# A change to a kernel

A Trainium2 kernel in raw Bass. Each change is traced through the code before it is run; then its result is given, and at the end why.

## The inputs

The reference program's inputs, by name, type and shape:

~~~text
x: float32 [3125, 128]
src: int32 [53125]
dst: int32 [53125]
edge_attr_32: float32 [53125, 32]
L0_gnn_We: float32 [32, 128]
L0_gnn_be: float32 [128]
L0_gnn_Ws: float32 [128, 128]
L0_gnn_bs: float32 [128]
L0_gnn_Wd: float32 [128, 128]
L0_gnn_bd: float32 [128]
L0_gnn_T1: float32 [128, 128]
L0_gnn_tb1: float32 [128]
L0_gnn_T2: float32 [128, 128]
L0_gnn_tb2: float32 [128]
L0_gnn_Wpd: float32 [128, 128]
L0_gnn_bpd: float32 [128]
L0_gnn_Wpe: float32 [128, 128]
L0_gnn_bpe: float32 [128]
L0_gnn_P1: float32 [128, 128]
L0_gnn_pb1: float32 [128]
L0_gnn_P2: float32 [128, 128]
L0_gnn_pb2: float32 [128]
L0_gnn_P3: float32 [128, 128]
L0_gnn_pb3: float32 [128]
~~~

## The kernel

This version passes the check below.

~~~python
from contextlib import ExitStack
import concourse.bass as bass
from concourse import mybir
F32 = mybir.dt.float32
I32 = mybir.dt.int32
ALU = mybir.AluOpType
ACT = mybir.ActivationFunctionType
AX = mybir.AxisListType
P = 128
NODES, EDGES, EDIM = 3125, 53125, 32
TILES = 4
GROUPS = 4
GROUP = TILES * P
STEPS = -(-EDGES // (GROUPS * GROUP))
NG = STEPS * GROUPS
SHIFT = 30
WIN = 96
SLAB = GROUPS * SHIFT
SPAN = SLAB - SHIFT + WIN
LEFT = NG // 2 * SHIFT + WIN // 2 - (NG + 1) * GROUP * NODES // (2 * EDGES)
SLABS = STEPS + 1
SLOPE = 0.2
EPS = 1e-5
CHUNK = 512
PEEL = 3
TCHUNKS = -(-NODES // P)
TBANKS = -(-TCHUNKS // 4)
TROWS = TCHUNKS * P
LAST = SHIFT * (NG - 1)
OUT_ROWS = LAST + WIN
COLS = max(OUT_ROWS, LEFT + TROWS)
END = SLAB - SHIFT
NCH = -(-OUT_ROWS // CHUNK)
assert NODES + LEFT < OUT_ROWS
W_NAMES = ["WsT", "T1", "WdT", "T2T", "Wpe", "Wpd", "P1", "P2", "P3"]
W_FIRST = 2
B_NAMES = ["be", "bs", "bd", "tb2", "bpd", "bpe", "pb1", "pb2"]
def gnn_resnorm(nc, x, xT, srcT, dstT, eT, weights, WeT, bcols, brows, out):
    with ExitStack() as ctx:
        def sb(name, shape, dt=F32):
            return ctx.enter_context(nc.sbuf_tensor(name, shape, dt))
        def psum(name, shape):
            return ctx.enter_context(nc.psum_tensor(name, shape, F32))
        def sem(name):
            return ctx.enter_context(nc.semaphore(name))
        table_src = nc.dram_tensor("table_src", (TROWS, P), F32, kind="Internal").ap()
        table_dst = nc.dram_tensor("table_dst", (TROWS, P), F32, kind="Internal").ap()
        w_sb = sb("w_sb", [P, len(W_NAMES), P])
        wet_sb = sb("wet_sb", [P, EDIM])
        bc_sb = sb("bc_sb", [P, len(B_NAMES)])
        br_sb = sb("br_sb", [1, 2, P])
        xt_sb = sb("xt_sb", [P, COLS])
        tab = sb("tab", [P, TCHUNKS, P])
        dst_i = sb("dst_i", [P, NG * TILES], I32)
        dst_f = sb("dst_f", [P, NG * TILES])
        rel = sb("rel", [P, NG, TILES])
        base_f = sb("base_f", [P, NG])
        bad = sb("bad", [P, NG * TILES])
        badsum = sb("badsum", [P, 1])
        flag = sb("flag", [1, 1], I32)
        iota_f = sb("iota_f", [P, WIN])
        ident = sb("ident", [P, P])
        ones = sb("ones", [P, P])
        bsum = sb("bsum", [P, 2])
        bias = sb("bias", [P, 2, 3])
        w_neg = sb("w_neg", [P, 3, P])
        eps_sb = sb("eps_sb", [P, 1])
        w_src = sb("w_src", [P, P])
        w_dst = sb("w_dst", [P, P])
        w_msg = sb("w_msg", [P, P])
        c_rows = sb("c_rows", [P, P])
        deg_w = sb("deg_w", [P, P])
        idx = sb("idx", [P, 2, 2 * TILES], I32)
        xg = sb("xg", [P, GROUPS, GROUP])
        xgt = sb("xgt", [P, 2, GROUP])
        xspan = sb("xspan", [P, SPAN])
        oh = sb("oh", [P, GROUPS, TILES, WIN])
        ohsum = sb("ohsum", [P, GROUPS, WIN])
        lhs = sb("lhs", [P, GROUPS, GROUP])
        rhs = sb("rhs", [P, GROUPS, P])
        h_pre = sb("h_pre", [P, GROUP])
        h_sb = sb("h_sb", [P, 2, GROUP])
        acc = sb("acc", [P, 2, SPAN])
        slab = sb("slab", [P, 2, 2, SLAB])
        xslab = sb("xslab", [P, 2, SLAB])
        hid = sb("hid", [P, 2, 3, 2, SLAB])
        stats = sb("stats", [SLAB, 2, 6])
        mv = sb("mv", [SLAB, 2, 2])
        sd = sb("sd", [SLAB, 2])
        rstd = sb("rstd", [SLAB, 2])
        y_raw = sb("y_raw", [SLAB, 2, P])
        y_sb = sb("y_sb", [SLAB, 2, P])
        gsrc = sb("gsrc", [P, TILES], I32)
        gdst_i = sb("gdst_i", [P, TILES], I32)
        gdst = sb("gdst", [P, TILES])
        gpre = sb("gpre", [P, 2, P])
        goh = sb("goh", [P, CHUNK])
        giota = sb("giota", [P, CHUNK])
        full = sb("full", [P, 2, NCH * CHUNK])
        ps_t = psum("ps_t", [P, 4, GROUP])
        ps_h = psum("ps_h", [P, 2, GROUP])
        ps_m = psum("ps_m", [P, GROUP])
        ps_l = psum("ps_l", [P, GROUP])
        WINDOWS, TURNED, OHT = 0, 1, 2
        wfirst_in, wrest_in, b_in, dst_in = (sem(k) for k in ("wfirst_in", "wrest_in", "b_in", "dst_in"))
        xt_in = [sem(f"xt_in{k}") for k in range((TBANKS + 1) // 2)]
        iota_done, ident_zero, ident_done = sem("iota_done"), sem("ident_zero"), sem("ident_done")
        ones_done, acc_clear, bias_sum, bias_done = sem("ones_done"), sem("acc_clear"), sem("bias_sum"), sem("bias_done")
        wsrc_mm, wsrc_copied, c_mm, c_copied = sem("wsrc_mm"), sem("wsrc_copied"), sem("c_mm"), sem("c_copied")
        rest_mm, rest_copied, neg_done = sem("rest_mm"), sem("rest_copied"), sem("neg_done")
        ts_mm, ts_copied, ts_stored = sem("ts_mm"), sem("ts_copied"), sem("ts_stored")
        rel_step, bad_done, flag_mm, flag_done = sem("rel_step"), sem("bad_done"), sem("flag_mm"), sem("flag_done")
        idx_in = [sem(f"idx_in{h}") for h in range(2)]
        e_in = [sem(f"e_in{h}") for h in range(2)]
        gathered = [sem(f"gathered{g}") for g in range(GROUPS)]
        x_turned, x_copied = sem("x_turned"), sem("x_copied")
        span_ready, win_mm, win_ready = sem("span_ready"), sem("win_mm"), sem("win_ready")
        oh_ready, oh_turned, oht_ready, ohsum_ready = sem("oh_ready"), sem("oh_turned"), sem("oht_ready"), sem("ohsum_ready")
        pre_done, pre_added, h_ready = sem("pre_done"), sem("pre_added"), sem("h_ready")
        seg_done, acc_added, acc_moved = sem("seg_done"), sem("acc_added"), sem("acc_moved")
        slab_ready, xslab_ready, layer_mm, layer_act, stats_done, var_done, sd_done, rstd_done, y_ready, y_out = (
            [sem(f"{k}{lane}") for lane in range(2)] for k in (
                "slab_ready", "xslab_ready", "layer_mm", "layer_act", "stats_done", "var_done", "sd_done",
                "rstd_done", "y_ready", "y_out"))
        g_td_mm, g_td_copied, g_td_stored = sem("g_td_mm"), sem("g_td_copied"), sem("g_td_stored")
        g_in, g_dst, g_gath, g_pre = sem("g_in"), sem("g_dst"), sem("g_gath"), sem("g_pre")
        g_added, g_h, g_oh, g_mm, g_acc, g_clear, g_iota = (
            sem(k) for k in ("g_added", "g_h", "g_oh", "g_mm", "g_acc", "g_clear", "g_iota"))
        def W(name):
            return w_sb[:, W_NAMES.index(name), :]
        def B(name, n=1):
            k = B_NAMES.index(name)
            return bc_sb[:, k:k + n]
        def wait(eng, s, value):
            if not isinstance(value, int) or value > 0:
                eng.wait_ge(s, value)
        def after(i, g):
            return (i, g + 1) if g + 1 < GROUPS else (i + 1, 0)
        def chunks(b):
            return range(b * 4, min(b * 4 + 4, TCHUNKS))
        def store_bank(eng, table, b):
            c = slice(chunks(b).start, chunks(b).stop)
            return eng.dma_start(table[c.start * P:c.stop * P, :].rearrange("(c p) f -> p c f", p=P), tab[:, c, :])
        def xt_chunk(c):
            return xt_sb[:, LEFT + c * P:LEFT + (c + 1) * P]
        block = ctx.enter_context(nc.Block())
        @block.sync
        def _(sp):
            def load_idx(i, half):
                for g in (2 * half, 2 * half + 1):
                    wait(sp, gathered[g], 16 * TILES * i)
                c = (i * (GROUPS * TILES)) + half * 2 * TILES
                sp.dma_start(idx[:, half, :], srcT[:, bass.ds(c, 2 * TILES)]).then_inc(idx_in[half], 16)
            def load_e(i, half):
                wait(sp, pre_done, (i - 1) * GROUPS + 2 * half + 2)
                sp.dma_start(lhs[WIN:P, 2 * half:2 * half + 2, :],
                             eT[bass.ds(i * GROUPS + 2 * half, 2)].rearrange("n k c -> k n c")).then_inc(e_in[half], 16)
            def step(i):
                for half in range(2):
                    load_idx(i, half)
                    load_e(i, half)
            load_idx(0, 0)
            sp.dma_start(w_sb[:, 0:W_FIRST, :], weights[:, 0:W_FIRST, :]).then_inc(wfirst_in, 16)
            load_idx(0, 1)
            edges_of_xt = [0] + [LEFT + (k + 1) * 8 * P for k in range(len(xt_in) - 1)] + [COLS]
            for k in range(len(xt_in)):
                c = slice(edges_of_xt[k], edges_of_xt[k + 1])
                sp.dma_start(xt_sb[:, c], xT[:, c]).then_inc(xt_in[k], 16)
            load_e(0, 0)
            load_e(0, 1)
            for b in range(TBANKS):
                sp.wait_ge(ts_copied, b + 1)
                store_bank(sp, table_src, b).then_inc(ts_stored, 16)
            for i in range(1, PEEL):
                step(i)
            with sp.Fori(PEEL, STEPS) as i:
                step(i)
            sp.wait_ge(flag_done, 1)
            wrong = sp.value_load(flag[0:1, 0:1], min_val=0, max_val=NG * GROUP)
            with sp.If(wrong > 0):
                for b in range(TBANKS):
                    sp.wait_ge(g_td_copied, b + 1)
                    store_bank(sp, table_dst, b).then_inc(g_td_stored, 16)
                def general_group(n):
                    wait(sp, g_mm, n * (TILES * NCH))
                    sp.dma_start(gsrc[:, :], srcT[:, bass.ds(n * TILES, TILES)]).then_inc(g_in, 16)
                    sp.dma_start(lhs[WIN:P, 0, :], eT[n]).then_inc(g_in, 16)
                general_group(0)
                with sp.Fori(1, NG) as n:
                    general_group(n)
        @block.gpsimd
        def _(pool):
            bound, nothing = pool.alloc_register("bound"), pool.alloc_register("nothing")
            pool.reg_mov(nothing, 0)
            def gather(i, g, table):
                n = i * GROUPS + g
                wait(pool, pre_added, n - GROUPS + 1)
                if g % 2 == 0:
                    pool.wait_ge(idx_in[g // 2], (i + 1) * 16)
                pool.reg_add(bound, nothing, NODES - 1)
                for j in range(TILES):
                    col = (g % 2) * TILES + j
                    pool.indirect_dma_start(
                        out=xg[:, g, j * P:(j + 1) * P], out_offset=None, in_=table[:, :],
                        in_offset=bass.IndirectOffsetOnAxis(ap=idx[:, g // 2, col:col + 1], axis=0),
                        bounds_check=bound, oob_is_err=True).then_inc(gathered[g], 16)
            pool.memset(ident[:, :], 0.0).then_inc(ident_zero, 1)
            pool.iota(iota_f[:, :], [[1, WIN]], base=0, channel_multiplier=0,
                      allow_small_or_imprecise_dtypes=True).then_inc(iota_done, 1)
            pool.iota(base_f[:, :], [[SHIFT, NG]], base=0, channel_multiplier=0,
                      allow_small_or_imprecise_dtypes=True).then_inc(iota_done, 1)
            pool.wait_ge(ident_zero, 1)
            pool.affine_select(out=ident[:, :], in_=ident[:, :], compare_op=ALU.not_equal, fill=1.0,
                               base=0, pattern=[[-1, P]], channel_multiplier=1).then_inc(ident_done, 1)
            for g in range(GROUPS):
                gather(0, g, x)
            pool.wait_ge(ts_stored, 16 * TBANKS)
            for i in range(1, PEEL):
                for g in range(GROUPS):
                    gather(i, g, table_src)
            with pool.Fori(PEEL, STEPS) as i:
                for g in range(GROUPS):
                    gather(i, g, table_src)
            pool.wait_ge(flag_done, 1)
            wrong = pool.value_load(flag[0:1, 0:1], min_val=0, max_val=NG * GROUP)
            with pool.If(wrong > 0):
                pool.iota(giota[:, :], [[1, CHUNK]], base=0, channel_multiplier=0,
                          allow_small_or_imprecise_dtypes=True).then_inc(g_iota, 1)
                pool.wait_ge(g_td_stored, 16 * TBANKS)
                def general_gathers(n):
                    pool.wait_ge(g_in, (n + 1) * 32)
                    pool.wait_ge(g_dst, (n + 1) * 2)
                    wait(pool, g_h, n * TILES)
                    pool.reg_add(bound, nothing, TROWS - 1)
                    for side, table, index in ((0, table_src, gsrc), (1, table_dst, gdst_i)):
                        for j in range(TILES):
                            pool.indirect_dma_start(
                                out=xg[:, side, j * P:(j + 1) * P], out_offset=None, in_=table[:, :],
                                in_offset=bass.IndirectOffsetOnAxis(ap=index[:, j:j + 1], axis=0),
                                bounds_check=bound, oob_is_err=True).then_inc(g_gath, 16)
                general_gathers(0)
                with pool.Fori(1, NG) as n:
                    general_gathers(n)
        @block.tensor
        def _(pe):
            pe.wait_ge(wfirst_in, 16)
            pe.matmul(ps_m[:, 0:P], W("WsT"), W("T1"), start=True, stop=True).then_inc(wsrc_mm, 1)
            pe.wait_ge(wsrc_copied, 1)
            for b in range(TBANKS):
                pe.wait_ge(xt_in[b // 2], 16)
                wait(pe, ts_copied, b - 3)
                for c in chunks(b):
                    mm = pe.matmul(ps_t[:, b % 4, (c % 4) * P:(c % 4 + 1) * P], xt_chunk(c), w_src[:, :],
                                   start=True, stop=True)
                mm.then_inc(ts_mm, 1)
                if b == 0:
                    pe.wait_ge(b_in, 48)
                    pe.wait_ge(bias_sum, 2)
                    pe.wait_ge(ones_done, 1)
                    pe.matmul(ps_h[:, 0, 0:P], bsum[:, 1:2].to_broadcast([P, P]), W("T1"), start=True, stop=False)
                    pe.matmul(ps_h[:, 0, 0:P], ones[0:1, :], br_sb[0:1, 0, :], start=False, stop=True).then_inc(c_mm, 1)
                if b == 4:
                    pe.wait_ge(wrest_in, 16)
                    pe.matmul(ps_h[:, 1, P:2 * P], W("WdT"), W("T1"), start=True, stop=True)
                    pe.matmul(ps_h[:, 1, 2 * P:3 * P], W("T2T"), W("Wpe"), start=True, stop=True)
                    pe.matmul(ps_h[:, 1, 3 * P:4 * P], B("tb2").to_broadcast([P, P]), W("Wpe"), start=True, stop=True)
                    pe.matmul(ps_h[WIN:P, 1, 0:P], wet_sb[:, :], W("T1"), start=True, stop=True).then_inc(rest_mm, 1)
            pe.wait_ge(c_copied, 1)
            pe.wait_ge(rest_copied, 1)
            pe.wait_ge(ident_done, 1)
            pe.wait_ge(ts_copied, TBANKS)
            def windows(i):
                pe.wait_ge(span_ready, i + 1)
                wait(pe, win_ready, i)
                for g in range(GROUPS):
                    mm = pe.matmul(ps_t[0:WIN, WINDOWS, g * P:(g + 1) * P], xspan[:, g * SHIFT:g * SHIFT + WIN],
                                   w_dst[:, :], start=True, stop=True)
                mm.then_inc(win_mm, 1)
            def turn_one_hots(i, g):
                n = i * GROUPS + g
                pe.wait_ge(oh_ready, n + 1)
                wait(pe, oht_ready, n - 1)
                for j in range(TILES):
                    mm = pe.transpose(ps_t[0:WIN, OHT + g % 2, j * P:(j + 1) * P], oh[:, g, j, :], ident[:, :])
                mm.then_inc(oh_turned, 1)
            def turn(g):
                pe.wait_ge(gathered[g], 16 * TILES)
                wait(pe, x_copied, g)
                for j in range(TILES):
                    c = slice(j * P, (j + 1) * P)
                    mm = pe.transpose(ps_t[:, TURNED, c], xg[:, g, c], ident[:, :])
                mm.then_inc(x_turned, 1)
            def pre(i, g):
                n = i * GROUPS + g
                pe.wait_ge(oht_ready, n + 1)
                pe.wait_ge(win_ready, i + 1)
                pe.wait_ge(e_in[g // 2], (i + 1) * 16)
                wait(pe, pre_added, n - 1)
                x_rows = isinstance(i, int) and i == 0
                if x_rows:
                    pe.wait_ge(x_copied, g + 1)
                for j in range(TILES):
                    c = slice(j * P, (j + 1) * P)
                    mm = pe.matmul(ps_h[:, g % 2, c], lhs[:, g, c], rhs[:, g, :], start=True, stop=not x_rows)
                    if x_rows:
                        mm = pe.matmul(ps_h[:, g % 2, c], xgt[:, g % 2, c], w_src[:, :], start=False, stop=True)
                mm.then_inc(pre_done, 1)
            def seg(i, g):
                n = i * GROUPS + g
                pe.wait_ge(oh_ready, n + 1)
                wait(pe, acc_added, n)
                pe.wait_ge(h_ready, n + 1)
                for j in range(TILES):
                    mm = pe.matmul(ps_m[:, 0:WIN], h_sb[:, g % 2, j * P:(j + 1) * P], oh[:, g, j, :],
                                   start=(j == 0), stop=(j == TILES - 1))
                mm.then_inc(seg_done, 1)
            def layer(s, k, width=SLAB, lane=0):
                bank = ps_t[:, WINDOWS, :] if lane else ps_l[:, :]
                o = bank[:, 0:width]
                if k == 0:
                    wait(pe, var_done[lane], s)
                    pe.wait_ge(xslab_ready[lane], s + 1)
                    pe.wait_ge(slab_ready[lane], s + 1)
                    pe.matmul(o, W("Wpd"), xslab[:, lane, 0:width], start=True, stop=False)
                    pe.matmul(o, deg_w[:, :], slab[:, lane, 1, 0:width], start=False, stop=False)
                    pe.matmul(o, w_msg[:, :], slab[:, lane, 0, 0:width], start=False, stop=True).then_inc(layer_mm[lane], 1)
                elif k < 3:
                    pe.wait_ge(layer_act[lane], s * 3 + k)
                    pe.matmul(o, W(f"P{k}"), hid[:, lane, k - 1, 0, 0:width], start=True, stop=False)
                    pe.matmul(o, w_neg[:, k - 1, :], hid[:, lane, k - 1, 1, 0:width],
                              start=False, stop=True).then_inc(layer_mm[lane], 1)
                else:
                    o = bank[0:width, 0:P]
                    pe.wait_ge(layer_act[lane], s * 3 + 3)
                    pe.matmul(o, ones[0:1, 0:width], br_sb[0:1, 1, :], start=True, stop=False)
                    pe.matmul(o, xslab[:, lane, 0:width], ident[:, :], start=False, stop=False)
                    pe.matmul(o, hid[:, lane, 2, 0, 0:width], W("P3"), start=False, stop=False)
                    pe.matmul(o, hid[:, lane, 2, 1, 0:width], w_neg[:, 2, :], start=False, stop=True).then_inc(layer_mm[lane], 1)
            def step(i, k, last=False):
                for g in range(GROUPS):
                    if k == 0:
                        turn(g)
                    else:
                        pre(i, g)
                    if not (last and g == GROUPS - 1):
                        if g == GROUPS - 1:
                            windows(i + 1)
                        turn_one_hots(*after(i, g))
                    if k == 0:
                        pre(i, g)
                    if g >= 2 and k >= 1:
                        layer(i - 1, 2 * (g - 2))
                    if g >= 1:
                        seg(i, g - 1)
                    elif k >= 1:
                        seg(i - 1, GROUPS - 1)
                    if g >= 2 and k >= 1:
                        layer(i - 1, 2 * (g - 2) + 1)
            windows(0)
            turn_one_hots(0, 0)
            step(0, 0)
            pe.wait_ge(neg_done, 1)
            for i in range(1, PEEL):
                step(i, i)
            pe.wait_ge(bad_done, 1)
            pe.matmul(ps_t[0:1, TURNED, 0:1], badsum[:, :], ones[:, 0:1], start=True, stop=True).then_inc(flag_mm, 1)
            with pe.Fori(PEEL, STEPS - 1) as i:
                step(i, PEEL)
            step(STEPS - 1, PEEL, True)
            layer(STEPS - 1, 0, END)
            layer(STEPS - 1, 1, END)
            seg(STEPS - 1, GROUPS - 1)
            layer(STEPS - 1, 2, END)
            layer(0, 0, WIN, 1)
            layer(STEPS - 1, 3, END)
            for k in range(1, 4):
                layer(0, k, WIN, 1)
            pe.wait_ge(flag_done, 1)
            wrong = pe.value_load(flag[0:1, 0:1], min_val=0, max_val=NG * GROUP)
            with pe.If(wrong > 0):
                for b in range(TBANKS):
                    wait(pe, g_td_copied, b - 1)
                    for c in chunks(b):
                        mm = pe.matmul(ps_t[:, b % 2, (c % 4) * P:(c % 4 + 1) * P], xt_chunk(c), w_dst[:, :],
                                       start=True, stop=True)
                    mm.then_inc(g_td_mm, 1)
                pe.wait_ge(g_td_copied, TBANKS)
                def general_group(n):
                    pe.wait_ge(g_in, (n + 1) * 32)
                    for j in range(TILES):
                        m = n * TILES + j
                        wait(pe, g_h, m)
                        pe.matmul(ps_h[:, 0, 0:P], lhs[WIN:P, 0, j * P:(j + 1) * P], rhs[WIN:P, 0, :],
                                  start=True, stop=True).then_inc(g_pre, 1)
                        pe.wait_ge(g_h, m + 1)
                        for c in range(NCH):
                            q = m * NCH + c
                            wait(pe, g_acc, q)
                            pe.wait_ge(g_oh, q + 1)
                            pe.matmul(ps_t[:, 0, :], h_sb[:, 0, 0:P], goh[:, :], start=True, stop=True).then_inc(g_mm, 1)
                general_group(0)
                with pe.Fori(1, NG) as n:
                    general_group(n)
                with pe.Fori(0, STEPS) as s:
                    for k in range(4):
                        layer(s + STEPS, k)
                for k in range(4):
                    layer(2 * STEPS, k, WIN)
        @block.scalar
        def _(act):
            act.dma_start(dst_i[:, :], dstT).then_inc(dst_in, 16)
            act.dma_start(bc_sb[:, :], bcols).then_inc(b_in, 16)
            act.dma_start(br_sb[:, :, :], brows).then_inc(b_in, 16)
            act.dma_start(wet_sb[:, :], WeT).then_inc(b_in, 16)
            act.dma_start(w_sb[:, W_FIRST:, :], weights[:, W_FIRST:, :]).then_inc(wrest_in, 16)
            def copy_span(i):
                wait(act, win_mm, i)
                act.activation(xspan[:, :], xt_sb[:, bass.ds(i * SLAB, SPAN)], ACT.Copy).then_inc(span_ready, 1)
            def copy_windows(i):
                act.wait_ge(win_mm, i + 1)
                wait(act, pre_done, i * GROUPS)
                act.activation(rhs[0:WIN, :, :].rearrange("w g f -> w (g f)"), ps_t[0:WIN, WINDOWS, :],
                               ACT.Copy).then_inc(win_ready, 1)
            def copy_one_hots(i, g):
                n = i * GROUPS + g
                act.wait_ge(oh_turned, n + 1)
                wait(act, pre_done, n - GROUPS + 1)
                act.activation(lhs[0:WIN, g, :], ps_t[0:WIN, OHT + g % 2, :], ACT.Copy).then_inc(oht_ready, 1)
            def copy_turned(g):
                act.wait_ge(x_turned, g + 1)
                wait(act, pre_done, g - 1)
                act.activation(xgt[:, g % 2, :], ps_t[:, TURNED, :], ACT.Copy).then_inc(x_copied, 1)
            def copy_xslab(s, col, width=SLAB, lane=0):
                wait(act, layer_mm[lane], s * 4)
                act.activation(xslab[:, lane, 0:width], xt_sb[:, bass.ds(col, width)], ACT.Copy).then_inc(xslab_ready[lane], 1)
            def layer_out(s, k, width=SLAB, lane=0):
                act.wait_ge(layer_mm[lane], s * 4 + (k + 1))
                o = ps_t[:, WINDOWS, 0:width] if lane else ps_l[:, 0:width]
                act.activation(hid[:, lane, k, 0, 0:width], o, ACT.Relu, bias=bias[:, 0, k:k + 1])
                act.activation(hid[:, lane, k, 1, 0:width], o, ACT.Relu, bias=bias[:, 1, k:k + 1],
                               scale=-1.0).then_inc(layer_act[lane], 1)
            def deviation(s, width=SLAB, lane=0):
                act.wait_ge(var_done[lane], s + 1)
                act.activation(sd[0:width, lane:lane + 1], mv[0:width, lane, 1:2], ACT.Sqrt,
                               bias=eps_sb[0:width, :]).then_inc(sd_done[lane], 1)
            def store(s, row, width=SLAB, lane=0):
                act.wait_ge(y_ready[lane], s + 1)
                act.dma_start(out[bass.ds(row, width), :], y_sb[0:width, lane, :]).then_inc(y_out[lane], 16)
            def step(i, k, last=False):
                for g in range(GROUPS):
                    if k == 0:
                        copy_turned(g)
                    if not (last and g == GROUPS - 1):
                        if g == GROUPS - 1:
                            copy_windows(i + 1)
                        copy_one_hots(*after(i, g))
                    if g == 2 and not last:
                        copy_span(i + 1)
                    if g == 0 and k >= 2:
                        deviation(i - 2)
                    if g == 1 and k >= 2:
                        store(i - 2, (i - 2) * SLAB)
                    if g == 1 and k >= 1:
                        copy_xslab(i - 1, (i - 1) * SLAB)
                    if g == 2 and k >= 1:
                        layer_out(i - 1, 0)
                        layer_out(i - 1, 1)
                    if g == 3 and k >= 1:
                        layer_out(i - 1, 2)
            act.wait_ge(rest_mm, 1)
            act.activation(w_dst[:, :], ps_h[:, 1, P:2 * P], ACT.Copy)
            act.activation(w_msg[:, :], ps_h[:, 1, 2 * P:3 * P], ACT.Copy)
            act.activation(deg_w[:, :], ps_h[:, 1, 3 * P:4 * P], ACT.Copy)
            act.activation(rhs[WIN:P, :, :], ps_h[WIN:P, 1, None, 0:P].to_broadcast([EDIM, GROUPS, P]),
                           ACT.Copy).then_inc(rest_copied, 1)
            act.wait_ge(xt_in[0], 16)
            copy_span(0)
            copy_windows(0)
            copy_one_hots(0, 0)
            step(0, 0)
            for s in xt_in[1:]:
                act.wait_ge(s, 16)
            act.wait_ge(bias_done, 3)
            for i in range(1, PEEL):
                step(i, i)
            with act.Fori(PEEL, STEPS - 1) as i:
                step(i, PEEL)
            step(STEPS - 1, PEEL, True)
            copy_xslab(STEPS - 1, (STEPS - 1) * SLAB, END)
            copy_xslab(0, LAST, WIN, 1)
            deviation(STEPS - 2)
            layer_out(STEPS - 1, 0, END)
            store(STEPS - 2, (STEPS - 2) * SLAB)
            layer_out(STEPS - 1, 1, END)
            layer_out(STEPS - 1, 2, END)
            layer_out(0, 0, WIN, 1)
            layer_out(0, 1, WIN, 1)
            deviation(STEPS - 1, END)
            layer_out(0, 2, WIN, 1)
            store(STEPS - 1, (STEPS - 1) * SLAB, END)
            deviation(0, WIN, 1)
            store(0, LAST, WIN, 1)
            act.wait_ge(y_out[0], 16 * STEPS)
            act.wait_ge(y_out[1], 16)
            act.wait_ge(flag_done, 1)
            wrong = act.value_load(flag[0:1, 0:1], min_val=0, max_val=NG * GROUP)
            with act.If(wrong > 0):
                def general_slab(s, col, width=SLAB):
                    copy_xslab(s, col, width)
                    for k in range(3):
                        layer_out(s, k, width)
                    deviation(s, width)
                    store(s, col, width)
                with act.Fori(0, STEPS) as s:
                    general_slab(s + STEPS, s * SLAB)
                general_slab(2 * STEPS, LAST, WIN)
                act.wait_ge(y_out[0], 16 * (STEPS + SLABS))
        @block.vector
        def _(dve):
            dve.memset(ones[:, :], 1.0).then_inc(ones_done, 1)
            dve.memset(eps_sb[:, :], EPS)
            dve.memset(acc[:, :, :], 0.0).then_inc(acc_clear, 1)
            dve.wait_ge(iota_done, 2)
            dve.wait_ge(dst_in, 16)
            dve.tensor_scalar(dst_f[:, :], dst_i[:, :], float(LEFT), None, ALU.add).then_inc(rel_step, 1)
            dve.wait_ge(rel_step, 1)
            dve.tensor_tensor(rel[:, :, :], dst_f[:, :].rearrange("p (n j) -> p n j", j=TILES),
                              base_f[:, :, None].to_broadcast([P, NG, TILES]), ALU.subtract).then_inc(rel_step, 1)
            dve.wait_ge(wsrc_mm, 1)
            dve.tensor_copy(w_src[:, :], ps_m[:, 0:P]).then_inc(wsrc_copied, 1)
            dve.wait_ge(b_in, 48)
            dve.tensor_tensor(bsum[:, 0:1], B("be"), B("bs"), ALU.add).then_inc(bias_sum, 1)
            dve.wait_ge(bias_sum, 1)
            dve.tensor_tensor(bsum[:, 1:2], bsum[:, 0:1], B("bd"), ALU.add).then_inc(bias_sum, 1)
            dve.wait_ge(c_mm, 1)
            dve.tensor_copy(c_rows[:, :], ps_h[:, 0, 0:P]).then_inc(c_copied, 1)
            dve.wait_ge(c_copied, 1)
            for b in range(TBANKS):
                n = len(chunks(b))
                dve.wait_ge(ts_mm, b + 1)
                dve.tensor_tensor(tab[:, b * 4:b * 4 + n, :], ps_t[:, b % 4, 0:n * P].rearrange("p (c f) -> p c f", c=n),
                                  c_rows[:, None, :].to_broadcast([P, n, P]), ALU.add).then_inc(ts_copied, 1)
            def layer_constants():
                dve.tensor_tensor(bias[:, 0, 0:1], B("bpd"), B("bpe"), ALU.add).then_inc(bias_done, 1)
                dve.tensor_copy(bias[:, 0, 1:3], B("pb1", 2)).then_inc(bias_done, 1)
                dve.wait_ge(wrest_in, 16)
                dve.tensor_scalar(w_neg[:, :, :], w_sb[:, W_NAMES.index("P1"):, :], -SLOPE, None, ALU.mult).then_inc(neg_done, 1)
                dve.wait_ge(bias_done, 2)
                dve.tensor_scalar(bias[:, 1, :], bias[:, 0, :], -1.0, None, ALU.mult).then_inc(bias_done, 1)
            def count_bad():
                relv = rel[:, :, :].rearrange("p n j -> p (n j)")
                dve.tensor_scalar(bad[:, :], relv, 0.0, None, ALU.is_lt).then_inc(rel_step, 1)
                dve.wait_ge(rel_step, 3)
                dve.scalar_tensor_tensor(out=bad[:, :], in0=relv, scalar=float(WIN - 1), in1=bad[:, :],
                                         op0=ALU.is_gt, op1=ALU.add).then_inc(rel_step, 1)
                dve.wait_ge(rel_step, 4)
                dve.tensor_reduce(badsum[:, :], bad[:, :], AX.X, ALU.add).then_inc(bad_done, 1)
            def one_hots(i, g):
                n = i * GROUPS + g
                wait(dve, seg_done, n - GROUPS + 1)
                dve.tensor_tensor(
                    oh[:, g, :, :], iota_f[:, None, 0:WIN].to_broadcast([P, TILES, WIN]),
                    rel[:, bass.ds(n, 1), :].rearrange("p a j -> p (a j)")[:, :, None].to_broadcast([P, TILES, WIN]),
                    ALU.is_equal).then_inc(oh_ready, 1)
                dve.wait_ge(oh_ready, n + 1)
                dve.tensor_reduce(ohsum[:, g, :], oh[:, g, :, :].rearrange("p j w -> p w j"), AX.X,
                                  ALU.add).then_inc(ohsum_ready, 1)
            def hidden(i, g):
                n = i * GROUPS + g
                dve.wait_ge(pre_done, n + 1)
                dve.wait_ge(gathered[g], (i + 1) * (16 * TILES))
                wait(dve, h_ready, n)
                if isinstance(i, int) and i == 0:
                    dve.tensor_tensor(h_pre[:, :].rearrange("p (j f) -> p j f", j=TILES),
                                      ps_h[:, g % 2, :].rearrange("p (j f) -> p j f", j=TILES),
                                      c_rows[:, None, :].to_broadcast([P, TILES, P]), ALU.add).then_inc(pre_added, 1)
                else:
                    dve.tensor_tensor(h_pre[:, :], ps_h[:, g % 2, :], xg[:, g, :], ALU.add).then_inc(pre_added, 1)
                dve.wait_ge(pre_added, n + 1)
                wait(dve, seg_done, n - 1)
                dve.scalar_tensor_tensor(out=h_sb[:, g % 2, :], in0=h_pre[:, :], scalar=SLOPE, in1=h_pre[:, :],
                                         op0=ALU.mult, op1=ALU.max).then_inc(h_ready, 1)
            def add_sums(i, g, moves):
                n = i * GROUPS + g
                wait(dve, acc_moved, moves * 2)
                wait(dve, acc_added, n)
                dve.wait_ge(ohsum_ready, n + 1)
                o = g * SHIFT
                dve.tensor_tensor(acc[:, 1, o:o + WIN], acc[:, 1, o:o + WIN], ohsum[:, g, :], ALU.add)
                dve.wait_ge(seg_done, n + 1)
                dve.tensor_tensor(acc[:, 0, o:o + WIN], acc[:, 0, o:o + WIN], ps_m[:, 0:WIN], ALU.add).then_inc(acc_added, 1)
            def close_slab(s):
                dve.wait_ge(acc_added, (s + 1) * GROUPS)
                wait(dve, layer_mm[0], s * 4)
                dve.tensor_copy(slab[:, 0, :, :], acc[:, :, 0:SLAB]).then_inc(slab_ready[0], 1)
                dve.wait_ge(slab_ready[0], s + 1)
                dve.tensor_copy(acc[:, :, 0:SPAN - SLAB], acc[:, :, SLAB:SPAN]).then_inc(acc_moved, 1)
                dve.wait_ge(acc_moved, s * 2 + 1)
                dve.memset(acc[:, :, SPAN - SLAB:SPAN], 0.0).then_inc(acc_moved, 1)
            def hand_on(s, groups, col, width, lane=0):
                dve.wait_ge(acc_added, groups)
                wait(dve, layer_mm[lane], s * 4)
                dve.tensor_copy(slab[:, lane, :, 0:width], acc[:, :, col:col + width]).then_inc(slab_ready[lane], 1)
            def statistics(s, width=SLAB, lane=0):
                y = ps_t[0:width, WINDOWS, 0:P] if lane else ps_l[0:width, 0:P]
                dve.wait_ge(layer_mm[lane], s * 4 + 4)
                dve.bn_stats(stats[0:width, lane, :], y).then_inc(stats_done[lane], 1)
                dve.wait_ge(stats_done[lane], s + 1)
                dve.tensor_copy(y_raw[0:width, lane, :], y)
                dve.bn_aggr(mv[0:width, lane, :], stats[0:width, lane, :]).then_inc(var_done[lane], 1)
            def normalize(s, width=SLAB, lane=0):
                dve.wait_ge(sd_done[lane], s + 1)
                dve.reciprocal(rstd[0:width, lane:lane + 1], sd[0:width, lane:lane + 1]).then_inc(rstd_done[lane], 1)
                wait(dve, y_out[lane], s * 16)
                dve.wait_ge(rstd_done[lane], s + 1)
                dve.tensor_scalar(y_sb[0:width, lane, :], y_raw[0:width, lane, :], mv[0:width, lane, 0:1],
                                  rstd[0:width, lane:lane + 1], ALU.subtract, ALU.mult).then_inc(y_ready[lane], 1)
            def step(i, k, last=False):
                for g in range(GROUPS):
                    if not (last and g == GROUPS - 1):
                        one_hots(*after(i, g))
                    if g == 1 and k >= 2:
                        normalize(i - 2)
                    if g >= 1:
                        hidden(i, g - 1)
                    elif k >= 1:
                        hidden(i - 1, GROUPS - 1)
                    if g == 0 and k >= 2:
                        statistics(i - 2)
                    if g >= 2:
                        add_sums(i, g - 2, i)
                    elif k >= 1:
                        add_sums(i - 1, g + GROUPS - 2, i - 1)
                    if g == 1 and k >= 1:
                        close_slab(i - 1)
            dve.wait_ge(rel_step, 2)
            dve.wait_ge(acc_clear, 1)
            one_hots(0, 0)
            step(0, 0)
            layer_constants()
            count_bad()
            for i in range(1, PEEL):
                step(i, i)
            with dve.Fori(PEEL, STEPS - 1) as i:
                step(i, PEEL)
            step(STEPS - 1, PEEL, True)
            add_sums(STEPS - 1, GROUPS - 2, STEPS - 1)
            hand_on(STEPS - 1, NG - 1, 0, END)
            statistics(STEPS - 2)
            hidden(STEPS - 1, GROUPS - 1)
            normalize(STEPS - 2)
            add_sums(STEPS - 1, GROUPS - 1, STEPS - 1)
            hand_on(0, NG, END, WIN, 1)
            statistics(STEPS - 1, END)
            normalize(STEPS - 1, END)
            dve.wait_ge(flag_mm, 1)
            dve.tensor_copy(flag[:, :], ps_t[0:1, TURNED, 0:1]).then_inc(flag_done, 1)
            statistics(0, WIN, 1)
            normalize(0, WIN, 1)
            dve.wait_ge(flag_done, 1)
            wrong = dve.value_load(flag[0:1, 0:1], min_val=0, max_val=NG * GROUP)
            with dve.If(wrong > 0):
                for b in range(TBANKS):
                    n = len(chunks(b))
                    dve.wait_ge(g_td_mm, b + 1)
                    dve.tensor_copy(tab[:, b * 4:b * 4 + n, :].rearrange("p c f -> p (c f)"),
                                    ps_t[:, b % 2, 0:n * P]).then_inc(g_td_copied, 1)
                dve.memset(full[:, :, :], 0.0).then_inc(g_clear, 1)
                dve.wait_ge(g_clear, 1)
                dve.wait_ge(g_iota, 1)
                def general_group(n):
                    wait(dve, g_mm, n * (TILES * NCH))
                    dve.tensor_copy(gdst[:, :], dst_f[:, bass.ds(n * TILES, TILES)]).then_inc(g_dst, 1)
                    dve.tensor_copy(gdst_i[:, :], dst_i[:, bass.ds(n * TILES, TILES)]).then_inc(g_dst, 1)
                    dve.wait_ge(g_dst, (n + 1) * 2)
                    dve.wait_ge(g_gath, (n + 1) * (32 * TILES))
                    for j in range(TILES):
                        m = n * TILES + j
                        c = slice(j * P, (j + 1) * P)
                        dve.wait_ge(g_pre, m + 1)
                        dve.tensor_tensor(gpre[:, 0, :], ps_h[:, 0, 0:P], xg[:, 0, c], ALU.add).then_inc(g_added, 1)
                        dve.wait_ge(g_added, m * 2 + 1)
                        dve.tensor_tensor(gpre[:, 1, :], gpre[:, 0, :], xg[:, 1, c], ALU.add).then_inc(g_added, 1)
                        wait(dve, g_mm, m * NCH)
                        dve.wait_ge(g_added, m * 2 + 2)
                        dve.scalar_tensor_tensor(out=h_sb[:, 0, 0:P], in0=gpre[:, 1, :], scalar=SLOPE, in1=gpre[:, 1, :],
                                                 op0=ALU.mult, op1=ALU.max).then_inc(g_h, 1)
                        for k in range(NCH):
                            q = m * NCH + k
                            wait(dve, g_mm, q)
                            wait(dve, g_acc, q)
                            dve.tensor_scalar(goh[:, :], giota[:, :], float(CHUNK * k), gdst[:, j:j + 1],
                                              ALU.add, ALU.is_equal).then_inc(g_oh, 1)
                            dve.wait_ge(g_oh, q + 1)
                            part = slice(k * CHUNK, (k + 1) * CHUNK)
                            dve.tensor_tensor(full[:, 1, part], full[:, 1, part], goh[:, :], ALU.add)
                            dve.wait_ge(g_mm, q + 1)
                            dve.tensor_tensor(full[:, 0, part], full[:, 0, part], ps_t[:, 0, :], ALU.add).then_inc(g_acc, 1)
                general_group(0)
                with dve.Fori(1, NG) as n:
                    general_group(n)
                dve.wait_ge(g_acc, NG * TILES * NCH)
                def general_slab(s, col, width=SLAB):
                    dve.wait_ge(layer_mm[0], s * 4)
                    dve.tensor_copy(slab[:, 0, :, 0:width], full[:, :, bass.ds(col, width)]).then_inc(slab_ready[0], 1)
                    statistics(s, width)
                    normalize(s, width)
                with dve.Fori(0, STEPS) as s:
                    general_slab(s + STEPS, s * SLAB)
                general_slab(2 * STEPS, LAST, WIN)
def kernel(**inputs):
    import numpy as np
    import concourse.bacc as bacc
    from concourse.bass_utils import run_bass_kernel_spmd as run
    a = {k.replace("L0_gnn_", ""): np.ascontiguousarray(v) for k, v in inputs.items()}
    padded = NG * GROUP
    def edges(v, fill):
        full = np.full((padded,) + v.shape[1:], fill, v.dtype)
        full[:EDGES] = v
        return full.reshape((NG, P, TILES) + v.shape[1:])
    xT = np.zeros((P, COLS), a["x"].dtype)
    xT[:, LEFT:LEFT + NODES] = a["x"].T
    a["WsT"], a["WdT"], a["T2T"] = a["Ws"].T, a["Wd"].T, a["T2"].T
    arrays = {
        "x": a["x"],
        "xT": xT,
        "srcT": edges(a["src"], 0).transpose(1, 0, 2).reshape(P, -1),
        "dstT": edges(a["dst"], NODES).transpose(1, 0, 2).reshape(P, -1),
        "eT": edges(a["edge_attr_32"], 0).transpose(0, 3, 2, 1).reshape(NG, EDIM, GROUP),
        "weights": np.stack([a[k] for k in W_NAMES], axis=1),
        "WeT": a["We"].T,
        "bcols": np.stack([a[k] for k in B_NAMES], axis=1),
        "brows": np.stack([a["tb1"], a["pb3"]])[None],
    }
    nc = bacc.Bacc("TRN2", target_bir_lowering=False, num_devices=1)
    feed, args = {}, []
    for name, v in arrays.items():
        feed[f"in_{name}"] = np.ascontiguousarray(v)
        args.append(nc.dram_tensor(f"in_{name}", v.shape, mybir.dt.from_np(v.dtype), kind="ExternalInput").ap())
    args.append(nc.dram_tensor("out_rows", (OUT_ROWS, P), F32, kind="ExternalOutput").ap())
    gnn_resnorm(nc, *args)
    r = run(nc, [feed], core_ids=[0])
    return r.results[0]["out_rows"][LEFT:LEFT + NODES]
~~~

## The check

Each version is built for the chip and then run in the instruction-level simulator with its race detector on. The run must end, and the outputs must be finite and agree with the reference within bounds. A version can fail by a data race, a semaphore race, a deadlock, NaN or inf, wrong values, a read of memory that it has not written, or a refusal by the build. The simulator fills memory that was never written with NaN and refuses most reads of bytes that still belong to an earlier tile. The race detector takes semaphore waits and drains, with what follows from them, as order. Queue order serves between TensorE's matmuls and transposes, except in the row-tile case below; on another engine it does not order a compute instruction's write after an earlier compute instruction's read, whatever the distance. It also counts as data races, when nothing orders them, two engines on one PSUM bank and 32-partition quadrant, reads included; two matmuls from different row tiles of one tiling mode into one bank and quadrant; and two Pool instructions in which different Q7 cores both read or both write the same 16 partitions, the cores being counted from each operand's start partition. A wait on an engine's compute instruction covers its earlier compute instructions. Most reads of SBUF or PSUM bytes last written under another tensor's name are refused, padding included.

## Change 1, to the kernel above

~~~diff
--- before.py
+++ after.py
@@ -549,7 +549,7 @@
                 dve.tensor_scalar(bias[:, 1, :], bias[:, 0, :], -1.0, None, ALU.mult).then_inc(bias_done, 1)
             def count_bad():
                 relv = rel[:, :, :].rearrange("p n j -> p (n j)")
-                dve.tensor_scalar(bad[:, :], relv, 0.0, None, ALU.is_lt).then_inc(rel_step, 1)
+                dve.tensor_scalar(bad[:, :], relv, 1000.0, None, ALU.is_lt).then_inc(rel_step, 1)
                 dve.wait_ge(rel_step, 3)
                 dve.scalar_tensor_tensor(out=bad[:, :], in0=relv, scalar=float(WIN - 1), in1=bad[:, :],
                                          op0=ALU.is_gt, op1=ALU.add).then_inc(rel_step, 1)
~~~

### Trace

1. The diff has one hunk, in `count_bad`: the first compare over `relv` becomes `< 1000.0` instead of `< 0.0`. It touches the values in `bad`, then `badsum`, `flag`, and the five engines' `If(wrong > 0)`. Shapes, banks and increments stay the same.

2. Constants. 53125 / 2048 rounds up to STEPS = 26, so NG = 104 and NG * GROUP = 53248. LEFT = 1560 + 48 - floor(168000000 / 106250) = 1608 - 1581 = 27. TCHUNKS = 25, TBANKS = 7, TROWS = 3200, LAST = 3090, OUT_ROWS = 3186, COLS = 3227, NCH = 7.

3. What is the new count? `rel` is dst + 27 - 30n. An edge inside its window has rel in 0..95; it now gives 1 from `is_lt` and 0 from `is_gt`. Padding has 3125 + 27 - 3090 = 62 in the last group, so it also gives 1. With every edge in its window, each partition sums to 416 and the matmul with `ones` gives 416 * 128 = 53248, exact in fp32.

4. Does `value_load(..., max_val=NG * GROUP)` refuse that? The maximum is 53248 and the value equals it. An edge from 96 to 999 would add 2, but the window design gives no sign of such edges. The bound holds at equality. So `wrong > 0` is true on all five engines, and the general branch executes.

5. Are the general branch's indices in range? `gdst_i` reaches 3125 against a bound of 3199, and all 25 chunks of `table_dst` are stored. `xt_chunk(24)` ends at 27 + 3200 = 3227 = COLS. `full` has 3584 columns, and padding lands in column 3152, just after the returned rows. These close.

6. Entry of the branch on TensorE: the last commands before it are `layer(0, k, WIN, 1)` for k = 1..3. With lane 1, `bank = ps_t[:, WINDOWS, :]`, bank 0, and k = 3 writes y into `ps_t[0:96, 0, 0:128]`, bringing `layer_mm[1]` to 4. Then come `pe.wait_ge(flag_done, 1)`, the load of `flag`, and b = 0 of `pe.matmul(ps_t[:, b % 2, ...], xt_chunk(c), w_dst[:, :], ...)`, again bank 0, all four quadrants. `wait(pe, g_td_copied, b - 1)` has value -1 at b = 0, and the helper emits no wait.

7. Who still reads bank 0? VectorE issues `dve.tensor_copy(flag...).then_inc(flag_done, 1)` first and then `statistics(0, WIN, 1)`. That waits on `layer_mm[1]` 4 and reads `y = ps_t[0:96, 0, 0:128]` twice, through `bn_stats` and through `tensor_copy(y_raw...)`. Does `flag_done` = 1 cover these reads? It does not: its increment belongs to the command before them.

8. Is there another route from those reads to the matmul? They feed `stats_done[1]`, `var_done[1]`, and later `y_ready[1]`. TensorE waits on `var_done[lane]` only in `layer` with k = 0, and lane 1 used s = 0, which emits nothing. Its last wait before b = 0, apart from `flag_done`, is on `layer_act[1]` = 3, which comes from ScalarE's `layer_out`, before y exists. `flag_mm` and `flag_done` are settled earlier. `g_td_copied` first matters at b = 2. No edge reaches the reads.

9. Would the race detector count it? TensorE writes partitions 0..127 of bank 0, columns 0..511, while VectorE reads partitions 0..95, columns 0..127. It is both the same bytes and the same bank and quadrant. The Trainium skill's PSUM page says hardware neither arbitrates nor stalls such a pair and asks for semaphore guards by bank and quadrant. In the parent the branch was skipped, so this pair never met.

10. Remaining places, briefly. The rewrite of `tab` follows the old stores through `ts_stored`, the gathers and `gathered`. b = 1 writes bank TURNED, whose read of the flag is covered by `flag_done`. `general_group` reuses `goh` only after `g_mm` and `g_acc`. SP refills `gsrc` only after `g_mm`, which follows the gathers. The later slabs use `ps_l` with `var_done[0]` from 26. No earlier failure shows.

11. Weighing: the branch is taken with certainty for in-window data, and its first matmul has no order against the lane 1 statistics on any schedule. The final values could well be recomputed correctly, but the detector should report the PSUM pair first. The forecast is a data race on bank 0 of `ps_t`.

Verdict before the run: it fails with a data race (chance of passing: 9 in 100).

### Result

The version failed with a data race.

~~~text
PsumBankConflict: PSUM bank conflict (core 0): DVE READ(ps_t) and the earlier PE WRITE(ps_t) both use PSUM bank 0, partitions 0-31, and nothing orders them: the earlier instruction is PE instruction #1718 and engine DVE is only synchronized with PE instructions through #1714.
Prior Instruction I-1080 :  PE Matmult out=[dt.float32@ps_t_set+384:[[2048, 128], [1, 128]]] in=[dt.float32@w_dst_set:[[128, 128], [1, 128]], dt.float32@xt_sb_set+411:[[3227, 128], [1, 128]]] start_tensor_calc=True stop_tensor_calc=True tile_size=(128, 128) tile_position=(0, 0)  update:S[g_td_mm]++1
Current Instruction I-2306 : DVE BNStats wait:S[layer_mm1]>=4 out=[dt.float32@stats_set+6:[[12, 96], [1, 6]]] in=[dt.float32@ps_t_set:[[2048, 96], [1, 128]]]  update:S[stats_done1]++1
~~~

## Trying a fix

Steps 6 to 9 found it. PE #1718 is the b = 0, c = 3 matmul (`ps_t` +384, `xt_sb` +411); DVE knows PE only through #1714 when BNStats reads bank 0. TensorE must wait for `var_done[1]`, whose increment also covers the `y_raw` copy.

~~~diff
--- before.py
+++ after.py
@@ -379,4 +379,5 @@
             wrong = pe.value_load(flag[0:1, 0:1], min_val=0, max_val=NG * GROUP)
             with pe.If(wrong > 0):
+                pe.wait_ge(var_done[1], 1)
                 for b in range(TBANKS):
                     wait(pe, g_td_copied, b - 1)
~~~

`bn_aggr` increments `var_done[1]` after both reads of `y`, so the wait puts the first branch matmul behind them. VectorE reaches that increment after `layer_mm[1]` = 4, which TensorE issues before the branch, so no cycle forms. The semaphore rises only once. The remaining risk is a second fault deeper in the general branch, which now executes in full; its recounted waits and slab counts from 26 to 52 close. Chance of passing: 88 in 100.

The patched version passed the check.

The run confirms the added wait orders bank 0 and that no later fault shows; the patched version was not run on a chip. The patch cures the fault and keeps the threshold. "TensorE must wait for `var_done[1]`" is too strong: `y_ready[1]`, or raising `flag_done` after those statistics, would also order the reads.

## Why change 1 failed

The rule is the check's and the Trainium skill's PSUM page's: two engines on one bank and quadrant need order. Before the change the count was 0, so the skipped branch kept its bank 0 matmuls away from the lane 1 reads. By that page a chip does not arbitrate: it raises `PSUM_COLLISION` and can return wrong reads, so an overlap harms a chip run (not run). The c = 0 matmul also overwrites y itself.

The trace in hindsight. The right cause was reached. Steps 6 to 8 decided it and hold: no wait at b = 0, `flag_done` raised before the statistics, and no other edge back to TensorE.

Steps 3 and 4 took it that no edge lies above 95. The parent's pass supports that, since such an edge would have opened the branch there too, with the same unordered pair. The message settles that the branch ran, and the patched version's pass leaves no second fault that the check sees. Step 11's remark that the final values could be recomputed is supported by that pass only for the ordered version.

To carry over. When a change makes a previously skipped branch run, check each PSUM bank the branch touches against the reads and writes that other engines may still have pending there, and find a wait that orders each pair. The semaphore that opens the branch gives that order only for what came before its increment.
